# Final expert layer: deeper prefetch of gathered token rows and transposed activations, with a re-staggered prologue

A Trainium2 kernel in raw Bass, reviewed for correctness before it was run.

## The reference

~~~python
import numpy as np
import jax
import jax.numpy as jnp
def _softmax(x, axis=-1):
    return jax.nn.softmax(x, axis=axis)
def _gelu(x):
    return jax.nn.gelu(x, approximate=True)
def _silu(x):
    return jax.nn.silu(x)
def _sigmoid(x):
    return jax.nn.sigmoid(x)
def _layernorm(x, axis=-1, eps=1e-05):
    m = jnp.mean(x, axis=axis, keepdims=True)
    v = jnp.var(x, axis=axis, keepdims=True)
    return (x - m) / jnp.sqrt(v + eps)
def _scatter_add(tgt, idx, src, axis=0):
    return tgt.at[idx].add(src)
def _segment_sum(src, seg, n):
    return jax.ops.segment_sum(src, seg, n)
kernel_name = 'mk_metaformer_d2_conv_nhwc512_r4_8b817d'
def setup_inputs(seed: int=0):
    np.random.seed(seed)
    _w = jnp.asarray
    def _rec_inputs():
        import jax
        import jax.numpy as jnp
        _gk = jax.random.key(seed)
        x = -0.000125 + 0.9999 * jax.random.normal(jax.random.fold_in(_gk, 1), (16, 16, 16, 128), jnp.float32)
        return x
    x = _rec_inputs()
    def _L0_conv_setup():
        import jax, jax.numpy as jnp
        import numpy as np
        GROUPS = 8
        STRIDES = (1, 1)
        DILATION = (1, 1)
        key = jax.random.key(seed)
        k1, k2, k3 = jax.random.split(key, 3)
        inputs = jax.random.normal(k1, (16, 16, 16, 128), dtype=jnp.float32)
        kernel = jax.random.normal(k2, (3, 3, 128 // GROUPS, 128), dtype=jnp.float32) * 0.05
        bias = jax.random.normal(k3, (128,), dtype=jnp.float32) * 0.05
        return {'inputs': inputs, 'kernel': kernel, 'bias': bias}
    _L0_conv_all = _L0_conv_setup()
    _L0_conv_in = {k: v for k, v in _L0_conv_all.items() if k in ('kernel', 'bias')}
    del _L0_conv_all
    def _L0_ffn_setup():
        import jax, jax.numpy as jnp
        import numpy as np
        NUM_EXPERTS = 32
        GROUP_SIZE = 4
        NUM_GROUPS = NUM_EXPERTS // GROUP_SIZE
        C_CAP = 1.0
        key = jax.random.key(seed)
        ks = jax.random.split(key, 5)
        B, S, H = (16, 512, 128)
        D_FF = int(H * 4 * (2.0 / 3.0))
        x = jax.random.normal(ks[0], (B, S, H), dtype=jnp.float32)
        W_router = jax.random.normal(ks[1], (H, NUM_EXPERTS), dtype=jnp.float32) * (1.0 / np.sqrt(H))
        b_router = jnp.zeros((NUM_EXPERTS,), dtype=jnp.float32)
        W_up = jax.random.normal(ks[2], (NUM_GROUPS, H, D_FF), dtype=jnp.float32) * (1.0 / np.sqrt(H))
        b_up = jnp.zeros((NUM_GROUPS, D_FF), dtype=jnp.float32)
        W_down = jax.random.normal(ks[3], (NUM_EXPERTS, D_FF, H), dtype=jnp.float32) * (1.0 / np.sqrt(D_FF))
        b_down = jnp.zeros((NUM_EXPERTS, H), dtype=jnp.float32)
        return {'x': x, 'W_router': W_router, 'b_router': b_router, 'W_up': W_up, 'b_up': b_up, 'W_down': W_down, 'b_down': b_down}
    _L0_ffn_all = _L0_ffn_setup()
    _L0_ffn_in = {k: v for k, v in _L0_ffn_all.items() if k in ('W_router', 'b_router', 'W_up', 'b_up', 'W_down', 'b_down')}
    del _L0_ffn_all
    def _L1_conv_setup():
        import jax, jax.numpy as jnp
        import numpy as np
        D_MODEL = 128
        N_HEAD = 16
        HEAD_DIM = D_MODEL // N_HEAD
        SCALE = HEAD_DIM ** (-0.5)
        SIZE = (16, 16)
        WINDOW = (8, 8)
        SHIFT = (4, 4)
        WS = WINDOW[0] * WINDOW[1]
        NW = SIZE[0] // WINDOW[0] * (SIZE[1] // WINDOW[1])
        def _rel_pos_index(window):
            w0, w1 = window
            coords = np.stack(np.meshgrid(np.arange(w0), np.arange(w1), indexing='ij')).reshape(2, -1)
            rel = (coords[:, :, None] - coords[:, None, :]).transpose(1, 2, 0)
            rel[:, :, 0] += w0 - 1
            rel[:, :, 1] += w1 - 1
            rel[:, :, 0] *= 2 * w1 - 1
            return rel.sum(-1)
        def _shift_mask(size, window, shift):
            H, W = size
            w0, w1 = window
            s0, s1 = shift
            img = np.zeros((H, W))
            cnt = 0
            h_slices = (slice(0, -w0), slice(-w0, -s0), slice(-s0, None)) if s0 > 0 else (slice(None),)
            w_slices = (slice(0, -w1), slice(-w1, -s1), slice(-s1, None)) if s1 > 0 else (slice(None),)
            for hs in h_slices:
                for ws_ in w_slices:
                    img[hs, ws_] = cnt
                    cnt += 1
            win = img.reshape(H // w0, w0, W // w1, w1).transpose(0, 2, 1, 3).reshape(-1, w0 * w1)
            return (win[:, None, :] != win[:, :, None]).astype(np.float32)
        REL_IDX = jnp.asarray(_rel_pos_index(WINDOW))
        MASK = jnp.asarray(-100.0 * _shift_mask(SIZE, WINDOW, SHIFT))
        key = jax.random.key(seed)
        k1, k2, k3, k4 = jax.random.split(key, 4)
        x = jax.random.normal(k1, (8, SIZE[0], SIZE[1], D_MODEL), dtype=jnp.float32)
        qkv_w = jax.random.normal(k2, (3 * D_MODEL, D_MODEL), dtype=jnp.float32) * D_MODEL ** (-0.5)
        qkv_b = jax.random.normal(k3, (3 * D_MODEL,), dtype=jnp.float32) * 0.02
        bias_table = jax.random.normal(k4, ((2 * WINDOW[0] - 1) * (2 * WINDOW[1] - 1), N_HEAD), dtype=jnp.float32) * 0.02
        return {'x': x, 'qkv_w': qkv_w, 'qkv_b': qkv_b, 'bias_table': bias_table}
    _L1_conv_all = _L1_conv_setup()
    _L1_conv_in = {k: v for k, v in _L1_conv_all.items() if k in ('qkv_w', 'qkv_b', 'bias_table')}
    del _L1_conv_all
    def _L1_ffn_setup():
        import jax, jax.numpy as jnp
        import numpy as np
        NUM_EXPERTS = 8
        TOP_K = 2
        key = jax.random.key(seed)
        ks = jax.random.split(key, 5)
        B, T, D, H, E = (8, 1024, 128, 384, NUM_EXPERTS)
        scale = 0.02
        x = jax.random.normal(ks[0], (B, T, D), dtype=jnp.float32)
        gate_w = jax.random.normal(ks[1], (E, D), dtype=jnp.float32) * scale
        w1 = jax.random.normal(ks[2], (E, H, D), dtype=jnp.float32) * scale
        w3 = jax.random.normal(ks[3], (E, H, D), dtype=jnp.float32) * scale
        w2 = jax.random.normal(ks[4], (E, D, H), dtype=jnp.float32) * scale
        return {'x': x, 'gate_w': gate_w, 'w1': w1, 'w3': w3, 'w2': w2}
    _L1_ffn_all = _L1_ffn_setup()
    _L1_ffn_in = {k: v for k, v in _L1_ffn_all.items() if k in ('gate_w', 'w1', 'w3', 'w2')}
    del _L1_ffn_all
    return {'x': x, 'L0_conv_kernel': _L0_conv_in['kernel'], 'L0_conv_bias': _L0_conv_in['bias'], 'L0_ffn_W_router': _L0_ffn_in['W_router'], 'L0_ffn_b_router': _L0_ffn_in['b_router'], 'L0_ffn_W_up': _L0_ffn_in['W_up'], 'L0_ffn_b_up': _L0_ffn_in['b_up'], 'L0_ffn_W_down': _L0_ffn_in['W_down'], 'L0_ffn_b_down': _L0_ffn_in['b_down'], 'L1_conv_qkv_w': _L1_conv_in['qkv_w'], 'L1_conv_qkv_b': _L1_conv_in['qkv_b'], 'L1_conv_bias_table': _L1_conv_in['bias_table'], 'L1_ffn_gate_w': _L1_ffn_in['gate_w'], 'L1_ffn_w1': _L1_ffn_in['w1'], 'L1_ffn_w3': _L1_ffn_in['w3'], 'L1_ffn_w2': _L1_ffn_in['w2']}
def reference(x, L0_conv_kernel, L0_conv_bias, L0_ffn_W_router, L0_ffn_b_router, L0_ffn_W_up, L0_ffn_b_up, L0_ffn_W_down, L0_ffn_b_down, L1_conv_qkv_w, L1_conv_qkv_b, L1_conv_bias_table, L1_ffn_gate_w, L1_ffn_w1, L1_ffn_w3, L1_ffn_w2):
    import jax
    import jax.numpy as jnp
    def _L0_conv_ref(inputs, kernel, bias):
        import jax, jax.numpy as jnp
        import numpy as np
        GROUPS = 8
        STRIDES = (1, 1)
        DILATION = (1, 1)
        out = jax.lax.conv_general_dilated(inputs, kernel, window_strides=STRIDES, padding='SAME', rhs_dilation=DILATION, dimension_numbers=('NHWC', 'HWIO', 'NHWC'), feature_group_count=GROUPS)
        out = out + bias
        return jax.nn.relu(out)
    def _L0_ffn_ref(x, W_router, b_router, W_up, b_up, W_down, b_down):
        import jax, jax.numpy as jnp
        import numpy as np
        NUM_EXPERTS = 32
        GROUP_SIZE = 4
        NUM_GROUPS = NUM_EXPERTS // GROUP_SIZE
        C_CAP = 1.0
        B, S, H = x.shape
        bs = B * S
        E = NUM_EXPERTS
        k = min(int(bs * C_CAP) // E, bs)
        xf = x.reshape(bs, H)
        h = xf @ W_router + b_router
        Sm = jax.nn.softmax(h, axis=-1)
        G_ek, idx_ek = jax.lax.top_k(Sm.T, k)
        tokens = xf[idx_ek]
        D_FF = W_up.shape[-1]
        tok_g = tokens.reshape(NUM_GROUPS, GROUP_SIZE, k, H)
        up = jnp.einsum('gjkh,ghf->gjkf', tok_g, W_up) + b_up[:, None, None, :]
        act = jax.nn.silu(up).reshape(E, k, D_FF)
        Eout = jnp.einsum('ekf,efh->ekh', act, W_down) + b_down[:, None, :]
        weighted = G_ek[..., None] * Eout
        y = jnp.zeros((bs, H), dtype=x.dtype).at[idx_ek.reshape(-1)].add(weighted.reshape(-1, H))
        return y.reshape(B, S, H)
    def _L1_conv_ref(x, qkv_w, qkv_b, bias_table):
        import jax, jax.numpy as jnp
        import numpy as np
        D_MODEL = 128
        N_HEAD = 16
        HEAD_DIM = D_MODEL // N_HEAD
        SCALE = HEAD_DIM ** (-0.5)
        SIZE = (16, 16)
        WINDOW = (8, 8)
        SHIFT = (4, 4)
        WS = WINDOW[0] * WINDOW[1]
        NW = SIZE[0] // WINDOW[0] * (SIZE[1] // WINDOW[1])
        def _rel_pos_index(window):
            w0, w1 = window
            coords = np.stack(np.meshgrid(np.arange(w0), np.arange(w1), indexing='ij')).reshape(2, -1)
            rel = (coords[:, :, None] - coords[:, None, :]).transpose(1, 2, 0)
            rel[:, :, 0] += w0 - 1
            rel[:, :, 1] += w1 - 1
            rel[:, :, 0] *= 2 * w1 - 1
            return rel.sum(-1)
        def _shift_mask(size, window, shift):
            H, W = size
            w0, w1 = window
            s0, s1 = shift
            img = np.zeros((H, W))
            cnt = 0
            h_slices = (slice(0, -w0), slice(-w0, -s0), slice(-s0, None)) if s0 > 0 else (slice(None),)
            w_slices = (slice(0, -w1), slice(-w1, -s1), slice(-s1, None)) if s1 > 0 else (slice(None),)
            for hs in h_slices:
                for ws_ in w_slices:
                    img[hs, ws_] = cnt
                    cnt += 1
            win = img.reshape(H // w0, w0, W // w1, w1).transpose(0, 2, 1, 3).reshape(-1, w0 * w1)
            return (win[:, None, :] != win[:, :, None]).astype(np.float32)
        REL_IDX = jnp.asarray(_rel_pos_index(WINDOW))
        MASK = jnp.asarray(-100.0 * _shift_mask(SIZE, WINDOW, SHIFT))
        n, H, W, c = x.shape
        w0, w1 = WINDOW
        part = x.reshape(n, H // w0, w0, W // w1, w1, c)
        part = part.transpose(0, 1, 3, 2, 4, 5).reshape(n * NW, WS, c)
        qkv = (part @ qkv_w.T + qkv_b).reshape(n * NW, WS, 3, N_HEAD, HEAD_DIM)
        q, k, v = (qkv[:, :, 0] * SCALE, qkv[:, :, 1], qkv[:, :, 2])
        attn = jnp.einsum('wihd,wjhd->whij', q, k)
        bias = bias_table[REL_IDX].transpose(2, 0, 1)
        attn = attn.reshape(n, NW, N_HEAD, WS, WS) + bias[None, None] + MASK[None, :, None]
        attn = jax.nn.softmax(attn, axis=-1).reshape(n * NW, N_HEAD, WS, WS)
        out = jnp.einsum('whij,wjhd->wihd', attn, v).reshape(n * NW, WS, c)
        out = out.reshape(n, H // w0, W // w1, w0, w1, c)
        return out.transpose(0, 1, 3, 2, 4, 5).reshape(n, H, W, c)
    def _L1_ffn_ref(x, gate_w, w1, w3, w2):
        import jax, jax.numpy as jnp
        import numpy as np
        NUM_EXPERTS = 8
        TOP_K = 2
        B, T, D = x.shape
        E = gate_w.shape[0]
        xf = x.reshape(-1, D)
        N = xf.shape[0]
        gate_logits = xf @ gate_w.T
        weights, indices = jax.lax.top_k(gate_logits, TOP_K)
        weights = jax.nn.softmax(weights, axis=-1)
        combine = jnp.zeros((N, E), dtype=xf.dtype).at[jnp.arange(N)[:, None], indices].add(weights)
        out = jnp.zeros_like(xf)
        for e in range(E):
            h = jax.nn.silu(xf @ w1[e].T) * (xf @ w3[e].T)
            y = h @ w2[e].T
            out = out + combine[:, e:e + 1] * y
        return out.reshape(B, T, D)
    def _gn(v, G=32, eps=1e-05):
        B_, H_, W_, C_ = v.shape
        g = v.reshape(B_, H_, W_, G, C_ // G)
        m = jnp.mean(g, axis=(1, 2, 4), keepdims=True)
        s = jnp.var(g, axis=(1, 2, 4), keepdims=True)
        return ((g - m) / jnp.sqrt(s + eps)).reshape(v.shape)
    def _ln_c(v, eps=1e-06):
        m = jnp.mean(v, axis=-1, keepdims=True)
        s = jnp.var(v, axis=-1, keepdims=True)
        return (v - m) / jnp.sqrt(s + eps)
    def _ln_t(v, eps=1e-05):
        m = jnp.mean(v, axis=-1, keepdims=True)
        s = jnp.var(v, axis=-1, keepdims=True)
        return (v - m) / jnp.sqrt(s + eps)
    def _to_tokens(v):
        B_, H_, W_, C_ = v.shape
        return v.reshape(B_, H_ * W_, C_)
    def _from_tokens(t, like):
        return t.reshape(like.shape)
    x = x + _L0_conv_ref(_ln_c(x), L0_conv_kernel, L0_conv_bias)
    t = _to_tokens(x)
    t = t + _L0_ffn_ref(_ln_t(t), L0_ffn_W_router, L0_ffn_b_router, L0_ffn_W_up, L0_ffn_b_up, L0_ffn_W_down, L0_ffn_b_down)
    x = _from_tokens(t, x)
    x = x + _L1_conv_ref(_ln_c(x), L1_conv_qkv_w, L1_conv_qkv_b, L1_conv_bias_table)
    t = _to_tokens(x)
    t = t + _L1_ffn_ref(_ln_t(t), L1_ffn_gate_w, L1_ffn_w1, L1_ffn_w3, L1_ffn_w2)
    x = _from_tokens(t, x)
    return x
_drawn_inputs = setup_inputs
def setup_inputs(seed=0):
    import zlib
    import numpy as np
    out = dict(_drawn_inputs(seed))
    spreads = {'L0_ffn_b_router': (0.0, 0.495),
     'L0_ffn_b_up': (0.0, 0.714),
     'L0_ffn_b_down': (0.0, 0.434)}
    factors = {'L1_conv_qkv_b': 2.873,
     'L1_conv_bias_table': 8.0,
     'L1_ffn_gate_w': 8.0,
     'L1_ffn_w1': 8.0,
     'L1_ffn_w3': 8.0,
     'L1_ffn_w2': 8.0}
    for name, (base, spread) in spreads.items():
        noise = np.random.default_rng([zlib.crc32(name.encode()), seed]).standard_normal(out[name].shape)
        drawn = base * np.exp(spread * noise) if base else spread * noise
        out[name] = jnp.asarray(drawn.astype(out[name].dtype))
    for name, factor in factors.items():
        out[name] = (out[name] * factor).astype(out[name].dtype)
    return out
~~~

## The kernel before

This version passed the check below.

Parts that the change does not touch are left out, as marked.

~~~python
from contextlib import ExitStack
import concourse.bass as bass
from concourse import mybir
F32 = mybir.dt.float32
F16 = mybir.dt.float16
I32 = mybir.dt.int32
BF16 = mybir.dt.bfloat16
ALU = mybir.AluOpType
ACT = mybir.ActivationFunctionType
AX = mybir.AxisListType
P = 128
IMAGES, SIDE = 16, 16
TOKENS = IMAGES * SIDE * SIDE
TILES = TOKENS // P
BLOCKS = TILES // 4
PAD = SIDE + 2
TAPS = 9
EXPERTS_B, GROUPS_B = 32, 8
CAP = TOKENS // EXPERTS_B
FF_B = 341
CHUNKS_B = [(0, 128), (128, 128), (256, FF_B - 256)]
DOWN_B = [P, P, FF_B - 2 * P + 1]
ROW_B = P + EXPERTS_B
HEADS, HDIM, WIN = 16, 8, 64
SCALE = HDIM ** -0.5
CHUNKS_C = 4
EXPERTS_D, FF_D = 8, 384
CHUNKS_D = FF_D // P
PAIRS = 2 * TOKENS
WORD_D = 8
EARLY_D = 6
TILES_D = PAIRS // P + EXPERTS_D
RUN_D = TILES_D - 1
ROWS_D = 6
OUT_D = 6
X_AHEAD = 4
ID_SHIFT = 2048
RANK_BITS = [16, 14]
STRIDES = [4 ** k for k in reversed(range(RANK_BITS[0] // 2))]
SEG = TOKENS // 4
HALF = SEG // 2
def constants():
    import numpy as np
    p = np.arange(P)
    j, e = p // EXPERTS_B, p % EXPERTS_B
    parts = {}
    parts["ident"] = np.eye(P)
    parts["same_expert"] = e[:, None] == e[None, :]
    parts["earlier_segment"] = (e[:, None] == e[None, :]) & (j[:, None] < j[None, :])
    parts["head_of_4"] = (p[:, None] // HDIM) % 4 == np.arange(4)[None, :]
    parts["half"] = (p[:, None] // WIN) == np.arange(2)[None, :]
    u = np.arange(TILES)
    parts["token_id"] = ((u // 4 + 8 * (u % 4))[None, :] * P + p[:, None]) - ID_SHIFT
    parts["same_e16"] = p[:, None] % 16 == np.arange(16)[None, :]
    parts["same_slot_hi"] = p[:, None] // 16 == np.arange(8)[None, :]
    parts["tri"] = p[:, None] <= p[None, :]
    parts["rank8"] = np.broadcast_to(EXPERTS_D - np.arange(EXPERTS_D), (P, EXPERTS_D))
    parts["restart"] = np.broadcast_to(np.arange(EXPERTS_D * TILES) % TILES != 0, (P, EXPERTS_D * TILES))
    parts["tile_no"] = np.broadcast_to(np.arange(TILES_D), (P, TILES_D))
    parts["lane"] = np.broadcast_to(np.arange(P), (P, P))
    parts["partition"] = p[:, None]
    windowed = (p // 8) % 2 * WIN + p // 16 * 8 + p % 8
    parts["to_window"] = p[:, None] == windowed[None, :]
    parts["pair_no"] = np.broadcast_to(1 + np.arange(2 * TILES), (P, 2 * TILES))
    parts["spare_row"] = PAIRS + P + np.arange(TILES_D)[None, :] * P + p[:, None]
    parts["digit"] = np.broadcast_to(8 ** np.arange(WORD_D), (P, WORD_D))
    parts["slot_hi"] = np.broadcast_to(np.tile(np.repeat(np.arange(8), 16), 2), (P, 8 * EXPERTS_B))
    parts["slot_lo"] = np.broadcast_to(np.repeat(np.arange(16), EXPERTS_B), (P, 16 * EXPERTS_B))
    def candidates(stride):
        return np.array([0, stride, 2 * stride, 0.5 - 3 * stride, 0.5 - 2 * stride])
    signs = np.array([1, 1, 1, -1, -1])
    moves = [candidates(b) - candidates(a) for a, b in zip(STRIDES, STRIDES[1:] + [0])]
    firsts = [signs + candidates(4 ** (bits // 2 - 1)) for bits in RANK_BITS]
    parts["first_candidates"] = np.broadcast_to(np.concatenate(firsts), (P, 5 * len(RANK_BITS)))
    parts["won"] = np.broadcast_to(np.concatenate([signs * n for n in STRIDES]), (P, 5 * len(STRIDES)))
    parts["move"] = np.broadcast_to(np.concatenate(moves), (P, 5 * len(STRIDES)))
    at, cols, n = {}, [], 0
    for name, a in parts.items():
        at[name] = (n, n + a.shape[1])
        n += a.shape[1]
        cols.append(a.astype(np.float32))
    return np.ascontiguousarray(np.concatenate(cols, 1)), at
def window_mask():
    import numpy as np
    region = np.zeros((SIDE, SIDE))
    cuts = (slice(0, -8), slice(-8, -4), slice(-4, None))
    for a, hs in enumerate(cuts):
        for b, ws in enumerate(cuts):
            region[hs, ws] = 3 * a + b
    win = region.reshape(2, 8, 2, 8).transpose(0, 2, 1, 3).reshape(2, 2, WIN)
    return (-100.0 * (win[:, :, :, None] != win[:, :, None, :])).astype(np.float32).reshape(2, P, WIN)
class Tally:
    def __init__(self):
        self.steps = 0
    def next(self):
        self.steps += 1
        return self.steps
    def now(self):
        return self.steps
def short_pipeline(n, parts):
    for k in range(n + max(lag for _, lag in parts)):
        for fn, lag in parts:
            if 0 <= k - lag < n:
                fn(k - lag)
def metaformer(nc, const_at, x, conv_w, conv_b, w_router, router_bias, w_up, up_bias, w_down,
               qkv_w, qk_bias, v_bias, rel_bias, mask, gate_w, w1, w3, w2, const, out):
    with ExitStack() as ctx:
        def sb(name, shape, dt=F32):
            return ctx.enter_context(nc.sbuf_tensor(name, shape, dt))
        def sem(name):
            return ctx.enter_context(nc.semaphore(name))
        def dram(name, shape, dt=F32):
            return nc.dram_tensor(name, shape, dt, kind="Internal").ap()
        psum = ctx.enter_context(nc.psum_tensor("psum", [P, 8, 512], F32))
# ... lines 115 to 175 left out
        TE = [P, TILES, EXPERTS_D]
# ... lines 177 to 204 left out
        PT = [P, 2 * TILES]
# ... lines 206 to 299 left out
        b_xg, b_xgt, b_up, b_act, b_down, b_y = (
            sem(f"b_{s}") for s in ("xg", "xgt", "up", "act", "down", "y"))
        b_w = [sem(f"b_w{i}") for i in range(2)]
        b_gath = [sem(f"b_gath{i}") for i in range(4)]
# ... lines 304 to 321 left out
        e_tr, e_xt, e_h1, e_h3, e_silu, e_act, e_yp, e_y, e_w, d_wout = (
            sem(f"e_{s}") for s in ("tr", "xt", "h1", "h3", "silu", "act", "yp", "y", "w", "wout"))
        e_ld = [sem(f"e_ld{i}") for i in range(ROWS_D)]
        e_st = [sem(f"e_st{i}") for i in range(OUT_D)]
# ... lines 326 to 330 left out
        CONV_LOADS = [(conv_sb[:], conv_w.rearrange("p (t c) -> p t c", t=TAPS)), (conv_bs[:], conv_b)]
        LOADS = [(cst[:, P:], const[:, P:]), (wr_sb[:], w_router), (br_sb[:], router_bias.partition_broadcast(P)),
# ... lines 333 to 345 left out
        def _(sp):
# ... lines 347 to 390 left out
            for b in range(OUT_D):
                sp.wait_ge(e_st[b], 16 * len(range(b, RUN_D, OUT_D)))
            for n in range(BLOCKS):
                for k, dst in enumerate((back1, back2)):
# ... lines 395 to 401 left out
        def _(pool):
# ... lines 403 to 415 left out
            def add_rows(e):
                pool.wait_ge(b_y, e // 4 + 1)
                if e > 1:
                    pool.wait_ge(b_sc[e % 2], 16 * (e // 2))
                nc.gpsimd.indirect_dma_start(
                    out=(y_even, y_odd)[e % 2][:, :],
                    out_offset=bass.IndirectOffsetOnAxis(ap=idx_w[:, e:e + 1], axis=0),
                    in_=y_b[:, e // 4 % 2, e % 4, :], in_offset=None, bounds_check=last_row,
                    oob_is_err=True, compute_op=ALU.add,
                ).then_inc(b_sc[e % 2], 16)
            LAG = 3
            for e in range(4 * LAG):
                fetch(e)
            pool.wait_ge(b_idx, 2)
            for e in range(EXPERTS_B):
                add_rows(e)
                if e + 4 * LAG < EXPERTS_B:
                    fetch(e + 4 * LAG)
            for c in range(1, CHUNKS_C):
                pool.wait_ge(c_ld[c], 16 * 2)
                pool.wait_ge(c_sum, c)
                tiles = slice(8 * c, 8 * c + 8)
                nc.gpsimd.tensor_tensor(x_tok[:, tiles, :], x_tok[:, tiles, :], extra[:, tiles, :],
                                        ALU.add).then_inc(c_sum, 1)
            def value_bias(t):
                pool.wait_ge(c_xn, t + 1)
                xs = x_tok[:, t:t + 1, :]
                nc.gpsimd.tensor_tensor(xs, xs, vb_sb[:].unsqueeze(1), ALU.add).then_inc(c_vb, 1)
            def values(t):
                pool.wait_ge(c_va, t + 1)
                if t > 1:
                    pool.wait_ge(c_av, t - 1)
                nc.gpsimd.tensor_tensor(
                    v_x[:, t % 2, :, :, :, 0:HDIM].rearrange("p w a h d -> p (w a) h d"),
                    extra[:, t:t + 1, :].rearrange("p o (a d) -> p (o a) d", d=HDIM).unsqueeze(2)
                    .to_broadcast([P, 16, 2, HDIM]),
                    C("half").unsqueeze(1).unsqueeze(3).to_broadcast([P, 16, 2, HDIM]), ALU.mult).then_inc(c_v, 1)
            def minus_peak(t):
                pool.wait_ge(c_mx, t + 1)
                v = score[:, t % 2, :].rearrange("p (h j) -> p h j", j=WIN)
                nc.gpsimd.tensor_tensor(v, v, peak[:, t % 2, :].unsqueeze(2).to_broadcast([P, HEADS, WIN]),
                                        ALU.subtract).then_inc(c_sub, 1)
            def residual(t):
                pool.wait_ge(c_o, t + 1)
                pool.wait_ge(c_vb, t + 1)
                xs = x_tok[:, t:t + 1, :]
                nc.gpsimd.tensor_tensor(xs, xs, att[:, t % 2:t % 2 + 1, :], ALU.add).then_inc(c_res, 1)
            short_pipeline(TILES, [(residual, 8), (values, 6), (minus_peak, 4), (value_bias, 1)])
            for k in range(2):
                pairs = slice(TILES * k, TILES * (k + 1))
                pool.wait_ge(d_oh, k + 1)
                nc.gpsimd.tensor_tensor(oh_value[:, pairs, 1, :], oh_tile[:, pairs, :],
                                        C("pair_no")[:, pairs].unsqueeze(2).to_broadcast([P, TILES, TILES_D]),
                                        ALU.mult).then_inc(d_oht, 1)
            pool.wait_ge(d_tab, 16 * BLOCKS)
            pool.wait_ge(d_idx, 1)
            last_token = nc.gpsimd.to_reg(TOKENS - 1)
            last_result = nc.gpsimd.to_reg(PAIRS + TILES_D * P - 1)
            def gather(t):
                if ROWS_D <= t < ROWS_D + X_AHEAD:
                    pool.wait_ge(e_tr, t - ROWS_D + 1)
                if t >= ROWS_D + X_AHEAD:
                    pool.wait_ge(e_yp, t - ROWS_D - X_AHEAD + 1)
                nc.gpsimd.indirect_dma_start(
                    out=rows_d[:, t % ROWS_D, :], out_offset=None, in_=normed[:, :],
                    in_offset=bass.IndirectOffsetOnAxis(ap=gather_i[:, t:t + 1], axis=0),
                    bounds_check=last_token, oob_is_err=True).then_inc(e_ld[t % ROWS_D], 16)
            def scatter(t):
                pool.wait_ge(e_y, t + 1)
                nc.gpsimd.indirect_dma_start(
                    out=results[:, :],
                    out_offset=bass.IndirectOffsetOnAxis(ap=dest_i[:, t:t + 1], axis=0),
                    in_=yx_d[:, t % OUT_D, 0, :], in_offset=None, bounds_check=last_result,
                    oob_is_err=True).then_inc(e_st[t % OUT_D], 16)
            AHEAD = 6
            for t in range(AHEAD):
                gather(t)
            pool.wait_ge(d_idx, 2)
            for t in range(RUN_D):
                if t + AHEAD < RUN_D:
                    gather(t + AHEAD)
                if t > 0:
                    scatter(t - 1)
            scatter(RUN_D - 1)
        @block.vector
        def _(dve):
            def stats_of(tiles):
                for t in range(tiles.start, tiles.stop):
                    ins = nc.vector.bn_stats(stats[:, t, :], x_tok[:, t, :])
                ins.then_inc(dve_seq, 1)
                dve.wait_ge(dve_seq, dve_n.next())
            def variance(tiles, var_ready, eps):
                even, odd = stats[:, tiles, 1], stats[:, tiles, 4]
                nc.vector.tensor_tensor(gap[:, tiles], even, odd, ALU.subtract)
                nc.vector.tensor_tensor(mean[:, tiles], even, odd, ALU.add)
                nc.vector.tensor_tensor(spread[:, tiles], stats[:, tiles, 2], stats[:, tiles, 5],
                                        ALU.add).then_inc(dve_seq, 1)
                dve.wait_ge(dve_seq, dve_n.next())
                nc.vector.tensor_scalar(mean[:, tiles], mean[:, tiles], 0.5, None, ALU.mult)
                nc.vector.scalar_tensor_tensor(gap[:, tiles], gap[:, tiles], 0.25, gap[:, tiles], ALU.mult, ALU.mult)
                nc.vector.tensor_scalar(spread[:, tiles], spread[:, tiles], 1.0 / P, eps, ALU.mult,
                                        ALU.add).then_inc(dve_seq, 1)
                dve.wait_ge(dve_seq, dve_n.next())
                nc.vector.tensor_tensor(var_eps[:, tiles], spread[:, tiles], gap[:, tiles],
                                        ALU.add).then_inc(var_ready, 1)
            def inverse_root(tiles, sqrt_done, n):
                dve.wait_ge(sqrt_done, n)
                nc.vector.reciprocal(rstd[:, tiles], std[:, tiles]).then_inc(dve_seq, 1)
                dve.wait_ge(dve_seq, dve_n.next())
            def norm(dst, t):
                return nc.vector.tensor_scalar(dst, x_tok[:, bass.ds(t, 1), :], mean[:, bass.ds(t, 1)],
                                               rstd[:, bass.ds(t, 1)], ALU.subtract, ALU.mult)
            def block_variance(n, var_ready, eps):
                tiles = slice(4 * n, 4 * n + 4)
                stats_of(tiles)
                variance(tiles, var_ready, eps)
            def block_norm(n, slot, sqrt_done, ready):
                inverse_root(slice(4 * n, 4 * n + 4), sqrt_done, n + 1)
                for k in range(4):
                    ins = norm(xn[:, slot, k, :], 4 * n + k)
                ins.then_inc(ready, 1)
            def variance_a(n):
                if n % 2 == 0:
                    dve.wait_ge(ld_x[n // 2], 16)
                block_variance(n, a_var, 1e-6)
            def norm_a(n):
                if n > 0:
                    dve.wait_ge(a_tr, n)
                block_norm(n, 0, a_sqrt, a_xn)
            def residual(n):
                dve.wait_ge(a_back, n + 1)
                dve.wait_ge(a_xn, n + 1)
                xs = x_tok[:, 4 * n:4 * n + 4, :]
                nc.vector.tensor_tensor(xs, psum[:, 4 + n % 2, :].rearrange("p (t c) -> p t c", c=P), xs,
                                        ALU.add).then_inc(a_res, 1)
            def variance_b(n):
                dve.wait_ge(a_res, n + 1)
                block_variance(n, b_var, 1e-5)
            def norm_b(n):
                if n > 0:
                    dve.wait_ge(b_tr, n)
                    dve.wait_ge(b_tab, 16 * n)
                block_norm(n, 1, b_sqrt, b_xn)
            short_pipeline(BLOCKS, [(variance_a, 0), (norm_a, 0), (norm_b, 4), (residual, 3), (variance_b, 3)])
            dve.wait_ge(b_logit, BLOCKS)
            dve.wait_ge(ld_w, 16 * len(LOADS))
            logits = psum[:, 6:8, :].rearrange("p a (t e) -> p (a t) e", e=EXPERTS_B)
            nc.vector.tensor_tensor(gate[:].rearrange("p (g j) e -> p g j e", j=4),
                                    logits.rearrange("p (j g) e -> p g j e", j=4),
                                    br_sb[:].unsqueeze(1).unsqueeze(1).to_broadcast([P, 8, 4, EXPERTS_B]),
                                    ALU.add).then_inc(dve_seq, 1)
            dve.wait_ge(dve_seq, dve_n.next())
            nc.vector.tensor_reduce(top[:], gate[:], AX.X, ALU.max).then_inc(dve_seq, 1)
            dve.wait_ge(dve_seq, dve_n.next())
            nc.vector.tensor_tensor(gate[:], gate[:], top[:].unsqueeze(2).to_broadcast([P, TILES, EXPERTS_B]),
# ... lines 571 to 892 left out
            def product(t):
# ... lines 894 to 898 left out
                nc.vector.tensor_tensor(act_d[:, b, :], silu_d[:, b, :], psum[:, 4 + b, 0:FF_D],
                                        ALU.mult).then_inc(e_act, 1)
            for t in range(RUN_D):
                product(t)
            dve.wait_ge(d_xback, 16)
# ... lines 904 to 914 left out
        def _(act):
# ... lines 916 to 1012 left out
            def exponent(t):
                b = t % 2
                act.wait_ge(c_sub, t + 1)
                if t > 1:
                    act.wait_ge(c_pt, 2 * t - 2)
                nc.scalar.activation(prob[:, b, :], score[:, b, :], ACT.Exp).then_inc(c_exp, 1)
            def evac_prob(t):
                b = t % 2
                if t > 1:
                    act.wait_ge(c_av, t - 1)
                for h in range(2):
                    act.wait_ge(c_pt, 2 * t + h + 1)
                    nc.scalar.copy(prob_t[:, b, 512 * h:512 * h + 512], psum[:, 6 + h, :]).then_inc(c_pe, 1)
            def evac_block(n):
                act.wait_ge(d_tr, n + 1)
                nc.scalar.copy(xt[:, n % 2, :], psum[:, 3 + n % 2, :]).then_inc(d_xt, 1)
            def early_block(t):
                if t == 4 * EARLY_D + 3:
                    act.wait_ge(d_var, 1)
                    nc.scalar.activation(std[:, 0:4 * EARLY_D], var_eps[:, 0:4 * EARLY_D],
                                         ACT.Sqrt).then_inc(d_sqrt, 1)
                if t == TILES - 1:
                    evac_block(0)
            def late_root():
                act.wait_ge(d_var, 2)
                nc.scalar.activation(std[:, 4 * EARLY_D:], var_eps[:, 4 * EARLY_D:], ACT.Sqrt).then_inc(d_sqrt, 1)
            act.sem_inc(d_xt, 2)
            short_pipeline(TILES, [(norm_tile, 0), (evac_query_value, 2), (evac_normed, 1), (later_roots, 0),
                                   (exponent, 5), (evac_prob, 6), (early_block, 6)])
            for n in range(1, BLOCKS):
                if n == EARLY_D - 1:
                    late_root()
                evac_block(n)
            act.wait_ge(d_dm, 1)
            nc.scalar.activation(ratio[:], ratio[:], ACT.Exp).then_inc(d_ex, 1)
            for k in range(2):
                pairs = slice(TILES * k, TILES * (k + 1))
                act.wait_ge(d_oh, k + 1)
                nc.scalar.activation(oh_value[:, pairs, 0, :], oh_tile[:, pairs, :], ACT.Copy,
                                     scale=C("partition")).then_inc(d_ohp, 1)
            def first_rows(t):
                act.wait_ge(e_tr, t + 1)
                nc.scalar.copy(yx_d[:, (t - X_AHEAD) % OUT_D, 1, :], psum[:, 7 * (t % 2), P:2 * P]).then_inc(e_xt, 1)
            act.wait_ge(d_map, 1)
            expert_of = tile_experts(mybir.EngineType.Activation)
            def tile_weights(t):
                if t > 2:
                    act.wait_ge(e_h3, t - 2)
                e = expert_of(t)
                nc.scalar.copy(w13_t[:, t % 3], w13_sb[:, bass.ds(e, 1), :, :]
                               .rearrange("p e k h -> p (e k) h")).then_inc(e_w, 1)
            def down_weights(t):
                if t > 3:
                    act.wait_ge(e_yp, t - 3)
                e = expert_of(t)
                nc.scalar.copy(w2_t[:, t % 4], w2_sb[:, bass.ds(e, 1), :, :]
                               .rearrange("p e k h -> p (e k) h")).then_inc(e_w, 1)
            def silu(t):
                act.wait_ge(e_h1, t + 1)
                if t > 2:
                    act.wait_ge(e_act, t - 2)
                nc.scalar.activation(silu_d[:, t % 3, :], psum[:, 1 + t % 3, 0:FF_D], ACT.Silu).then_inc(e_silu, 1)
            def evac_y(t):
                act.wait_ge(e_yp, t + 1)
                if t >= OUT_D:
                    act.wait_ge(e_st[t % OUT_D], 16 * (t // OUT_D))
                n = 2 * P if t + X_AHEAD < RUN_D else P
                nc.scalar.copy(yx_d[:, t % OUT_D].rearrange("p k c -> p (k c)")[:, 0:n],
                               psum[:, 7 * (t % 2), 0:n]).then_inc(e_y, 1)
            for t in range(X_AHEAD):
                first_rows(t)
                if t < 3:
                    tile_weights(t)
                    down_weights(t)
            for t in range(2):
                silu(t)
            for t in range(RUN_D):
                if t + 2 < RUN_D:
                    silu(t + 2)
                if t + 3 < RUN_D:
                    tile_weights(t + 3)
                    down_weights(t + 3)
                evac_y(t)
            for n in range(BLOCKS):
                act.wait_ge(f_back[n], 16 * 2)
                for t in range(4 * n, 4 * n + 4):
                    ins = nc.scalar.activation(back2[:, t, :], back2[:, t, :], ACT.Copy, scale=weights_i[:, 1, t:t + 1])
                ins.then_inc(f_scaled, 1)
        @block.tensor
        def _(pe):
            def transpose(dst, src):
                return nc.tensor.transpose(dst, src, ident)
            def transpose_a(n):
                pe.wait_ge(a_xn, n + 1)
                if n == 0:
                    pe.wait_ge(ld_ident, 16)
                if n > 0:
                    pe.wait_ge(a_pad, n)
                for k in range(4):
                    ins = transpose(psum[:, 0, P * k:P * (k + 1)], xn[:, 0, k, :])
                ins.then_inc(a_tr, 1)
            def convolve(n):
                if n == 0:
                    pe.wait_ge(ld_conv, 16 * len(CONV_LOADS))
                pe.wait_ge(a_pad, n + 1)
                if n > 1:
                    pe.wait_ge(a_relu, n - 1)
                for tap in range(TAPS):
                    dy, dx = tap // 3, tap % 3
                    ins = nc.tensor.matmul(psum[:, 2 + n % 2, :], conv_sb[:, tap, :],
                                           xpad[:, 2 * n:2 * n + 2, dy:dy + SIDE, dx:dx + SIDE],
                                           start=tap == 0, stop=tap == TAPS - 1)
                ins.then_inc(a_conv, 1)
            def transpose_back(n):
                pe.wait_ge(a_relu, n + 1)
                if n > 1:
                    pe.wait_ge(a_res, n - 1)
                for k in range(4):
                    ins = transpose(psum[:, 4 + n % 2, P * k:P * (k + 1)], conv_t[:, n % 2, P * k:P * (k + 1)])
                ins.then_inc(a_back, 1)
            def transpose_b(n):
                pe.wait_ge(b_xn, n + 1)
                if n > 0:
                    pe.wait_ge(b_xt, n)
                for k in range(4):
                    ins = transpose(psum[:, 1, P * k:P * (k + 1)], xn[:, 1, k, :])
                ins.then_inc(b_tr, 1)
            def route(n):
                if n == 0:
                    pe.wait_ge(ld_w, 16 * len(LOADS))
                pe.wait_ge(b_xt, n + 1)
                for k in range(4):
                    t = 4 * n + k
                    ins = nc.tensor.matmul(psum[:, 6 + t // 16, EXPERTS_B * (t % 16):EXPERTS_B * (t % 16 + 1)],
                                           xt[:, n % 2, P * k:P * (k + 1)], wr_sb[:], start=True, stop=True)
                ins.then_inc(b_logit, 1)
            short_pipeline(BLOCKS, [(transpose_a, 0), (transpose_b, 5), (convolve, 1), (transpose_back, 2),
                                    (route, 6)])
            pe.wait_ge(b_gate, 1)
            for g in range(8):
                ins = transpose(psum[:, g // 4, P * (g % 4):P * (g % 4 + 1)],
                                gate[:, 4 * g:4 * g + 4, :].rearrange("p j e -> p (j e)"))
                if g % 4 == 3:
                    ins.then_inc(b_gtr, 1)
            def rank_round(number):
                if number > 0:
                    pe.wait_ge(b_won, number)
                nc.tensor.matmul(psum[:, 2, 0:3], same16[:], start16[:], start=True, stop=False,
                                 skip_group_check=True)
                pe.wait_ge(b_sign, 2 * number + 2)
# ... lines 1163 to 1299 left out
                if n > 0:
                    pe.wait_ge(d_xt, 2 + n)
                    for k in range(4):
                        t = 4 * (n - 1) + k
                        ins = nc.tensor.matmul(psum[:, 2, EXPERTS_D * t:EXPERTS_D * (t + 1)],
                                               xt[:, (n - 1) % 2, P * k:P * (k + 1)], gw[:], start=True, stop=True)
                    ins.then_inc(d_log, 1)
            def early_gate(t):
                if t >= TILES - 3:
                    gate_block(t - (TILES - 3))
            short_pipeline(TILES, [(products, 2), (transpose_normed, 1), (transpose_prob, 6), (scores, 3),
                                   (weigh_values, 7), (early_gate, 7)])
            for n in range(3, BLOCKS + 1):
                gate_block(n)
            pe.wait_ge(d_sel, 1)
            flat = chosen[:].rearrange("p t e -> p (t e)")
            nc.tensor.matmul(psum[:, 3, 0:256], tri_b[:], flat, start=True, stop=True)
            nc.tensor.matmul(psum[:, 3, 256:512], ones_b[:], flat, start=True, stop=True).then_inc(d_pre, 1)
            pe.wait_ge(d_wt, 1)
            nc.tensor.matmul(psum[:, 7, 0:2 * TILES], C("to_window"), weights[:].rearrange("p k t -> p (k t)"),
                             start=True, stop=True).then_inc(d_wi, 1)
            for j in range(2 * TILES):
                if j % TILES == 0:
                    pe.wait_ge(d_lane, j // TILES + 1)
                    pe.wait_ge(d_oht, j // TILES + 1)
                    pe.wait_ge(d_ohp, j // TILES + 1)
                ins = nc.tensor.matmul(psum[:, 4, 0:2 * TILES_D], oh_lane[:, j, :],
                                       oh_value[:, j].rearrange("p a n -> p (a n)"), start=j == 0,
                                       stop=j == 2 * TILES - 1)
            ins.then_inc(d_inv, 1)
            pe.wait_ge(d_map, 1)
            pe.wait_ge(d_idx, 2)
            def rows_t(t):
                pe.wait_ge(e_ld[t % ROWS_D], 16 * (t // ROWS_D + 1))
                if t == 1:
                    pe.wait_ge(d_wout, 1)
                if 2 <= t < X_AHEAD + 2:
                    pe.wait_ge(e_xt, t - 1)
                if t >= X_AHEAD + 2:
                    pe.wait_ge(e_y, t - X_AHEAD - 1)
                ins = transpose(psum[:, 7 * (t % 2), P:2 * P], rows_d[:, t % ROWS_D, :])
                if t < X_AHEAD:
                    ins.then_inc(e_tr, 1)
            def up(t):
                b = t % 3
                x_t = yx_d[:, (t - X_AHEAD) % OUT_D, 1, :]
                pe.wait_ge(e_w, 2 * t + 1)
                if t < X_AHEAD:
                    pe.wait_ge(e_xt, t + 1)
                else:
                    pe.wait_ge(e_y, t - X_AHEAD + 1)
                if t > 2:
                    pe.wait_ge(e_silu, t - 2)
                for c in range(0, FF_D, P):
                    ins = nc.tensor.matmul(psum[:, 1 + b, c:c + P], w13_t[:, b, 0, c:c + P], x_t,
                                           start=True, stop=True)
                ins.then_inc(e_h1, 1)
                if t > 2:
                    pe.wait_ge(e_act, t - 2)
                for c in range(0, FF_D, P):
                    ins = nc.tensor.matmul(psum[:, 4 + b, c:c + P], w13_t[:, b, 1, c:c + P], x_t,
                                           start=True, stop=True)
                ins.then_inc(e_h3, 1)
            def down(t):
                pe.wait_ge(e_w, 2 * t + 2)
                pe.wait_ge(e_act, t + 1)
                if t > 1:
                    pe.wait_ge(e_y, t - 1)
                for k in range(CHUNKS_D):
                    ins = nc.tensor.matmul(psum[:, 7 * (t % 2), 0:P], act_d[:, t % 3, P * k:P * (k + 1)],
                                           w2_t[:, t % 4, k, :], start=k == 0, stop=k == CHUNKS_D - 1)
                ins.then_inc(e_yp, 1)
            for t in range(X_AHEAD):
                rows_t(t)
            for t in range(2):
                up(t)
            for t in range(RUN_D):
                if t + 2 < RUN_D:
                    up(t + 2)
                if t + X_AHEAD < RUN_D:
                    rows_t(t + X_AHEAD)
                down(t)
_IN_NAMES = ["x", "conv_w", "conv_b", "w_router", "b_router", "w_up", "b_up", "w_down",
             "qkv_w", "qk_bias", "v_bias", "rel_bias", "mask", "gate_w", "w1", "w3", "w2", "const"]
def lay_out(inputs):
    import numpy as np
    a = {k: np.asarray(v) for k, v in inputs.items()}
    k = a["L0_conv_kernel"]
    width = k.shape[2]
    conv = np.zeros((P, TAPS, P), k.dtype)
    for g in range(P // width):
        s = slice(g * width, (g + 1) * width)
        conv[s, :, s] = k.reshape(TAPS, width, P)[:, :, s].transpose(1, 0, 2)
    up = a["L0_ffn_W_up"]
    b_up = np.zeros((GROUPS_B, 3 * P), up.dtype)
    b_up[:, :FF_B] = a["L0_ffn_b_up"]
    down = np.zeros((EXPERTS_B, 3 * P, P), up.dtype)
    down[:, :FF_B] = a["L0_ffn_W_down"]
    down[:, FF_B] = a["L0_ffn_b_down"]
    w0 = np.stack(np.meshgrid(np.arange(8), np.arange(8), indexing="ij")).reshape(2, -1)
    rel = w0[:, :, None] - w0[:, None, :] + 7
    rel = rel[0] * 15 + rel[1]
    bias = a["L1_conv_bias_table"][rel].transpose(0, 2, 1)
    qb = a["L1_conv_qkv_b"]
    w2 = a["L1_ffn_w2"]
    v_cols = np.arange(P).reshape(HEADS // 2, 2, HDIM).transpose(1, 0, 2).ravel()
    qkv_cols = np.concatenate([np.arange(2 * P), 2 * P + v_cols])
    return {
        "x": a["x"].reshape(TOKENS, P),
        "conv_w": conv.reshape(P, TAPS * P),
        "conv_b": a["L0_conv_bias"].reshape(P, 1),
        "w_router": a["L0_ffn_W_router"],
        "b_router": a["L0_ffn_b_router"],
        "w_up": up.transpose(1, 0, 2),
        "b_up": b_up.reshape(GROUPS_B, 3, P).transpose(2, 0, 1),
        "w_down": down.reshape(EXPERTS_B, 3, P, P).transpose(2, 0, 1, 3).reshape(P, -1),
        "qkv_w": a["L1_conv_qkv_w"].T[:, qkv_cols],
        "qk_bias": qb[:2 * P].reshape(2, P).T,
        "v_bias": qb[2 * P:].reshape(1, P),
        "rel_bias": np.concatenate([bias, bias]).reshape(P, HEADS * WIN),
        "mask": window_mask(),
        "gate_w": a["L1_ffn_gate_w"].T,
        "w1": a["L1_ffn_w1"].transpose(2, 0, 1),
        "w3": a["L1_ffn_w3"].transpose(2, 0, 1),
        "w2": w2.transpose(2, 0, 1).reshape(CHUNKS_D, P, EXPERTS_D, P).transpose(1, 2, 0, 3),
    }
def kernel(**inputs):
    import numpy as _np
    import concourse.bacc as _bacc
    from concourse import mybir as _mybir
    from concourse.bass_utils import run_bass_kernel_spmd as _run
    nc = _bacc.Bacc("TRN2", target_bir_lowering=False, num_devices=1)
    laid = lay_out(inputs)
    laid["const"], const_at = constants()
    arrays, args = {}, []
    for name in _IN_NAMES:
        a = _np.ascontiguousarray(laid[name])
        arrays[f"in_{name}_dram"] = a
        args.append(nc.dram_tensor(f"in_{name}_dram", a.shape, _mybir.dt.from_np(a.dtype), kind="ExternalInput").ap())
    args.append(nc.dram_tensor("out_0_dram", (TOKENS, P), F32, kind="ExternalOutput").ap())
    metaformer(nc, const_at, *args)
    r = _run(nc, [arrays], core_ids=[0])
    return r.results[0]["out_0_dram"].reshape(IMAGES, SIDE, SIDE, P)
~~~

## The change

The last mixture-of-experts stage runs 71 tiles through gather, transpose, up projection, SiLU product, down projection and scatter. The change transposes input rows six tiles ahead instead of four. It also lets the GpSimd queue issue gathers nine tiles ahead of its scatter loop. The first two up projections and their SiLUs are woven into the longer prologue through `FIRST_UPS`, so that expert work starts while the last rows of the prologue are still being transposed.

~~~diff
--- before.py
+++ after.py
@@ -32,9 +32,11 @@
 TILES_D = PAIRS // P + EXPERTS_D
 RUN_D = TILES_D - 1
 ROWS_D = 6
 OUT_D = 6
-X_AHEAD = 4
+X_AHEAD = 6
+GATHERS_AHEAD = 9
+FIRST_UPS = [3, 4]
 ID_SHIFT = 2048
 RANK_BITS = [16, 14]
 STRIDES = [4 ** k for k in reversed(range(RANK_BITS[0] // 2))]
 SEG = TOKENS // 4
@@ -486,15 +488,14 @@
                     out=results[:, :],
                     out_offset=bass.IndirectOffsetOnAxis(ap=dest_i[:, t:t + 1], axis=0),
                     in_=yx_d[:, t % OUT_D, 0, :], in_offset=None, bounds_check=last_result,
                     oob_is_err=True).then_inc(e_st[t % OUT_D], 16)
-            AHEAD = 6
-            for t in range(AHEAD):
+            for t in range(GATHERS_AHEAD):
                 gather(t)
             pool.wait_ge(d_idx, 2)
             for t in range(RUN_D):
-                if t + AHEAD < RUN_D:
-                    gather(t + AHEAD)
+                if t + GATHERS_AHEAD < RUN_D:
+                    gather(t + GATHERS_AHEAD)
                 if t > 0:
                     scatter(t - 1)
             scatter(RUN_D - 1)
         @block.vector
@@ -1083,10 +1084,10 @@
                 first_rows(t)
                 if t < 3:
                     tile_weights(t)
                     down_weights(t)
-            for t in range(2):
-                silu(t)
+                if t in FIRST_UPS:
+                    silu(FIRST_UPS.index(t))
             for t in range(RUN_D):
                 if t + 2 < RUN_D:
                     silu(t + 2)
                 if t + 3 < RUN_D:
@@ -1370,10 +1371,10 @@
                                            w2_t[:, t % 4, k, :], start=k == 0, stop=k == CHUNKS_D - 1)
                 ins.then_inc(e_yp, 1)
             for t in range(X_AHEAD):
                 rows_t(t)
-            for t in range(2):
-                up(t)
+                if t in FIRST_UPS:
+                    up(FIRST_UPS.index(t))
             for t in range(RUN_D):
                 if t + 2 < RUN_D:
                     up(t + 2)
                 if t + X_AHEAD < RUN_D:
~~~

## The check

The check is the build for the chip, then a run in the instruction-level simulator with its race detector on. The run must end, and the outputs must be finite and agree with the reference within bounds. The ways it can end:

A. it passes
B. a data race: two accesses to the same memory (SBUF, PSUM or DRAM) that nothing orders, a PSUM bank conflict among them
C. a semaphore race: a wait that different increments can meet, or an increment or clear that is not ordered with a wait and can change what the wait sees
D. deadlock or hang: instructions wait on each other for ever, whether the build finds the cycle, the simulator stops, or the run times out
E. NaN or inf turns up in an output or on the way
F. wrong values: finite, but they differ from the reference by more than the check allows
G. a read of memory that was never written or still holds another tile's data, or an access out of bounds
H. the build refuses the kernel: no space, an operand or instruction that the hardware rules do not allow, or a check of the builder such as low-precision accumulation
I. the chip stops the program with an error

## The review, before the run

Constants: `TILES_D` = 72, `RUN_D` = 71, `ROWS_D` = `OUT_D` = 6, `X_AHEAD` = 6, `GATHERS_AHEAD` = 9.

**`yx_d`, the x half (most suspect, since `X_AHEAD` now equals `OUT_D`).** The slot `(t - X_AHEAD) % OUT_D` becomes t % 6.
- `evac_y(t)` writes x of tile t+6 into the slot that held x of tile t.
- The reader of the old contents is `up(t)`, issued two trips before `down(t)`. `evac_y` waits `e_yp >= t + 1`, which `down(t)` raises, so the overwrite follows the read.
- `up(t)` for t >= 6 waits `e_y >= t - 5`, which is `evac_y(t-6)`, the right writer.
- For t < 6 it waits `e_xt >= t + 1`, and `first_rows` fills slots 0..5 once each.

**`yx_d`, the y half.** `evac_y(t)` still waits `e_st[t % OUT_D]` for `scatter(t-6)`. It is unaffected.

**PSUM banks 0 and 7.** The even lead keeps x of tile t+6 in the same bank as y of tile t, as the single 2P-wide copy requires.
- `rows_t(2..7)` waits `e_xt >= t - 1`, the evacuation two tiles earlier. The largest value is 6, and `first_rows` gives exactly 6.
- `rows_t(t)` for t >= 8 waits `e_y >= t - 7`, which is `evac_y(t-8)`, the last reader of that bank.
- `down(0)` and `down(1)` have no wait of their own on the bank. `rows_t(6)` and `rows_t(7)` run just before them on the tensor engine and wait `e_xt` 5 and 6.
- `down` opens its accumulation after the transpose into the same bank, so no open sum loses its bits.
- `up` uses banks 1 to 6 only.

**`rows_d` slots.**
- Gathers 6..11 wait `e_tr >= t - 5`, which is `rows_t(t-6)`. `rows_t` raises `e_tr` for t < 6, so all six values exist.
- Gather 12 waits `e_yp >= 1`. `rows_t(6)` precedes `down(0)` in the tensor queue, so slot 0 has been read.
- In general gather t waits for `down(t-12)`, which follows `rows_t(t-6)`.
- The slots still hold at most six gathers outstanding, and each `e_ld` semaphore has one gather in flight.

**Prologue order.**
- Tensor queue: rows 0..3, `up(0)`, row 4, `up(1)`, row 5.
- Scalar queue: `first_rows` 0..3 with weights 0..2, `silu(0)`, `first_rows(4)`, `silu(1)`, `first_rows(5)`.
- `up(0)` needs `e_w >= 1` and `e_xt >= 1`, both raised before `silu(0)` blocks.
- `rows_t(4)` needs `e_xt >= 3`, and `first_rows(4)` needs `e_tr >= 5`.
- `rows_t(5)` needs `e_xt >= 4`, raised before `silu(0)`.
- `up(2)` needs `e_w >= 5`, which the prologue weights supply. `up(3)` needs 7, raised before `evac_y(0)` blocks. There is no cycle.

**GpSimd order.**
- Gathers 6..8 now precede `pool.wait_ge(d_idx, 2)` and wait on the tensor engine, which itself passes `d_idx` 2 and `d_wout`. No visible producer of either depends on those gathers.
- In steady state `gather(t+9)` waits `e_yp >= t - 2` and is followed by `scatter(t-1)` waiting `e_y >= t`.
- `rows_t(t+6)` needs the gather issued on GpSimd trip t-3, which sits behind `scatter(t-5)`. That needs `evac_y(t-5)`, already possible once `down(t-5)` is done.
- `evac_y(t)` needs `scatter(t-6)`, issued on trip t-5 behind `gather(t+4)`, which needs only `e_yp >= t - 7`.

**Tail.** Both `rows_t` and the 2P width of `evac_y` test `t + X_AHEAD < RUN_D`. No unwritten PSUM is read, and gathers cover 0..70 exactly once.

**Numerics.** The arithmetic and the pairing of tiles with experts are unchanged.

**Least trusted place.** The allocation lines are not shown. `first_rows` now touches the x half of slots 0 and 1 a little earlier, which would matter only if `yx_d` shared bytes with a buffer still live. All first writes follow `d_idx` 2 and `d_map`, so this is unlikely.

Chances: A 0.91, B 0.03, C 0.01, D 0.02, E 0.002, F 0.01, G 0.01, H 0.006, I 0.002.

Forecast: A

## The result

The version passed the check. It also gave the right result on a Trainium2 chip.

## An earlier try

An earlier version of this change failed with a data race:

~~~text
RaceCondition: Single-core race (core 0)
WRITE(arena_b) without proper synchronization with prior op READ(arena_b) which is Pool instruction #203, but this WRITE is only synchronized with Pool instructions through #202.
Prior Instruction I-680 :  PL TensorTensor wait:S[d_oh]>=1 out=[dt.bfloat16@arena_set+72:[[12288, 128], [144, 32], [1, 72]]] in=[dt.bfloat16@arena_b_set:[[6144, 128], [1, 2304]], dt.float32@cst_set+1167:[[2169, 128], [1, 32], [0, 72]]] op=AluOpType.mult  update:S[d_oht]++1
Current Instruction I-3815 : ACT TensorCopy out=[dt.float32@arena_b_set:[[3072, 128], [1, 768]]] in=[dt.float32@w13_sb_set:R[Activation_tmp_3822][[6144, 128], [1, 768]]]  update:S[e_w]++1
~~~

From that version to this one:

~~~diff
--- before.py
+++ after.py
@@ -1075,22 +1075,22 @@
                 nc.scalar.activation(silu_d[:, t % 3, :], psum[:, 1 + t % 3, 0:FF_D], ACT.Silu).then_inc(e_silu, 1)
             def evac_y(t):
                 act.wait_ge(e_yp, t + 1)
                 if t >= OUT_D:
                     act.wait_ge(e_st[t % OUT_D], 16 * (t // OUT_D))
                 n = 2 * P if t + X_AHEAD < RUN_D else P
                 nc.scalar.copy(yx_d[:, t % OUT_D].rearrange("p k c -> p (k c)")[:, 0:n],
                                psum[:, 7 * (t % 2), 0:n]).then_inc(e_y, 1)
             for t in range(X_AHEAD):
+                first_rows(t)
                 if t < 3:
                     tile_weights(t)
                     down_weights(t)
-                first_rows(t)
                 if t in FIRST_UPS:
                     silu(FIRST_UPS.index(t))
             for t in range(RUN_D):
                 if t + 2 < RUN_D:
                     silu(t + 2)
                 if t + 3 < RUN_D:
                     tile_weights(t + 3)
                     down_weights(t + 3)
                 evac_y(t)
~~~

## Which parts matter

Each of these was run through the same check:

- the change without its part at lines 490 to 491 (from `AHEAD = 6`) of the kernel before: deadlocked ("DeadlockException: Deadlock detected! / simulate(): machine quiescent with 6 timeline(s) still parked — deadlock: /   core 0 I-179: parked on SemWait { wait: SyncWait { sync_type: semaphore, id: 239, ant_name: Some("e_st0"), wait_mode: sem_ge_imm, wait_value: Some(192), wait_reg: None }, receive_overhead_ns: 0 }")

## Why

The two runs that failed both sit near what the change touches, and each shows a condition the passing version keeps.

**Gather coverage.** The passing version issues gathers 0 to 8 in `for t in range(GATHERS_AHEAD):`, and `gather(t + GATHERS_AHEAD)` continues from 9. With lines 490 to 491 left as before, the first loop stops at gather 5 and the main loop still starts at 9. Gathers 6, 7 and 8 are then never issued, and that run deadlocked. The cycle can be counted:
- Tensor queue: trip 0 runs `up(2)`, then `rows_t(6)`, then `down(0)`. `rows_t(6)` waits for `e_ld[0]` at 32, which holds only 16 from gather 0.
- GpSimd queue: the next gather on that semaphore is 12, on trip 3. It sits behind `scatter(0)` on trip 1, which waits `e_y` 1.
- Scalar queue: `evac_y(0)` would raise `e_y`, but it waits `e_yp` 1 from `down(0)`, which is behind `rows_t(6)`.

The printed waiter, `e_st0` at 192, matches the SP wait `16 * len(range(b, RUN_D, OUT_D))` for b = 0: 12 scatters times 16. It is the downstream victim of the cycle.

That run shows what a prologue count smaller than the main loop's offset does here. It does not show that nine is needed. By the code, a depth of six in both loops also issues gather 6 on trip 0, but this was not run.

**Shared SBUF bytes.** In the earlier try `tile_weights(0)` ran before `first_rows(0)`. The tool reports the Scalar copy writing `arena_b` while a GpSimd multiply with `wait:S[d_oh]>=1` may still read it. The read covers 2304 bf16, or 4608 bytes per partition, and the write covers 768 fp32, or 3072 bytes, from the same start. So the first weight buffer lies over part of the first half of `oh_tile`. The Scalar queue's own wait, `act.wait_ge(d_map, 1)`, did not cover that read.

With `first_rows(0)` first, the chain closes. The multiply raises `d_oht`. The tensor engine passes `pe.wait_ge(d_oht, j // TILES + 1)` before `rows_t(0)` raises `e_tr`. The Scalar engine waits `act.wait_ge(e_tr, t + 1)` before copying weights. The diff between the tries moves only this line, so the run decides it.

**Prologue interleave.** `FIRST_UPS` is read by both queues. `up(0)` follows `rows_t(3)`, and `silu(0)` follows `first_rows(3)`. If `silu(0)` stood after `first_rows(0)` with `up(0)` unmoved, `rows_t(3)` would wait for `e_xt` 2 from `first_rows(1)`. That copy would sit behind `silu(0)`, which waits for `up(0)`, itself behind `rows_t(3)`: a cycle (not run).

**`yx_d` and the banks.** The lead equals `OUT_D`, so x of tile t+6 takes the slot of tile t. `up(t)` precedes `down(t)` on the tensor engine, and `evac_y(t)` waits `e_yp` t+1, so the old x has been read. The lead is even, so x of tile t+6 and y of tile t share a bank, as the 2P-wide copy needs. An odd lead would put them in different banks (not run). `rows_t(6)` and `rows_t(7)` wait `e_xt` 5 and 6, so `first_rows` is done with bank 0 before `down(0)` writes it and with bank 7 before `down(1)` writes it.

**Not settled.** The allocation lines and the producers of `d_map` and `d_idx` are left out. Why `d_map` misses the multiply, and what else shares the arenas, cannot be read here.

## On a chip

The simulator's race detector reported nothing for this version. The skill's "PSUM — Partial Sum Buffer" page says the chip neither arbitrates nor stalls when two engines touch one bank and quadrant at once, so banks 0 and 7 rest on the semaphore chain in the code. This version also gave the right result on a Trainium2 chip.

## The review in hindsight

The forecast was right. The deciding steps were the counts: "gathers cover 0..70 exactly once" is the very condition whose loss deadlocked the partial version, and the slot, bank and `e_tr` counts hold.

One closing step was thin. "All first writes follow `d_idx` 2 and `d_map`, so this is unlikely" was stated without an edge. Of the two, the Scalar code shown waits itself only on `d_map`, and the earlier try showed that this wait does not cover the GpSimd read of `arena_b`. For the writes of `first_rows` the statement holds through their own wait on `e_tr`, which the tensor engine raises after passing `d_oht` and `d_idx` 2. For the weight copies it holds in this version because `first_rows(0)` comes before them on the Scalar queue.

The review suspected byte sharing, but for `yx_d`. The buffer the tool named was `arena_b`, written by the weight copy. "`first_rows` 0..3 with weights 0..2" lists the Scalar order without noticing that row-before-weight carries an ordering. The overlap itself lies in lines left out.

## What to carry to other kernels

When a prefetch depth appears both as a prologue count and as an offset in the main loop, check that the two together issue every index exactly once; a mismatch here became a deadlock. When buffers of different phases share bytes, find for each first write the waits on its own queue that reach every earlier reader and writer of those bytes, on every engine, and treat the order of neighbouring calls in a prologue as part of the synchronisation. A wait several lines earlier may cover the data's producer and still miss another engine's read.
